# Vector engine prepares each head's masked weights one head ahead in the additive attention layers, with the layer-1 slot tables of TensorE and ScalarE re-timed

A Trainium2 kernel in raw Bass, reviewed for correctness before it was run.

## The reference

~~~python
import numpy as np
import jax
import jax.numpy as jnp
def _softmax(x, axis=-1):
    return jax.nn.softmax(x, axis=axis)
def _gelu(x):
    return jax.nn.gelu(x, approximate=True)
def _silu(x):
    return jax.nn.silu(x)
def _sigmoid(x):
    return jax.nn.sigmoid(x)
def _layernorm(x, axis=-1, eps=1e-05):
    m = jnp.mean(x, axis=axis, keepdims=True)
    v = jnp.var(x, axis=axis, keepdims=True)
    return (x - m) / jnp.sqrt(v + eps)
def _scatter_add(tgt, idx, src, axis=0):
    return tgt.at[idx].add(src)
def _segment_sum(src, seg, n):
    return jax.ops.segment_sum(src, seg, n)
kernel_name = 'mk_adj_preln_d4_adj_r2_964129'
def setup_inputs(seed: int=0):
    np.random.seed(seed)
    _w = jnp.asarray
    def _rec_inputs():
        import jax
        import jax.numpy as jnp
        _gk = jax.random.key(seed)
        x = -0.0005207 + 1.001 * jax.random.normal(jax.random.fold_in(_gk, 1), (8, 1024, 128), jnp.float32)
        _a = jax.random.bernoulli(jax.random.fold_in(_gk, 2), 0.015625, (1024, 1024))
        _a = jnp.logical_or(_a, jnp.swapaxes(_a, -1, -2))
        _a = jnp.logical_or(_a, jnp.eye(1024, dtype=bool))
        adj = _a.astype(jnp.int32)
        return (x, adj)
    x, adj = _rec_inputs()
    def _L0_gnn_setup():
        import jax, jax.numpy as jnp
        import numpy as np
        import math
        CHUNK = 128
        NUM_HEADS = 4
        EPS = 1e-05
        key = jax.random.key(seed)
        ks = jax.random.split(key, 12)
        B, N, F = (4, 1024, 128)
        x = jax.random.normal(ks[0], (B, N, F), dtype=jnp.float32)
        adj_matrix = jax.random.randint(ks[1], (N, N), 0, 2, dtype=jnp.int32)
        s = 1.0 / math.sqrt(F)
        Wq = jax.random.normal(ks[2], (F, F), dtype=jnp.float32) * s
        bq = jnp.zeros((F,), dtype=jnp.float32)
        Wk = jax.random.normal(ks[3], (F, F), dtype=jnp.float32) * s
        bk = jnp.zeros((F,), dtype=jnp.float32)
        Wv = jax.random.normal(ks[4], (F, F), dtype=jnp.float32) * s
        bv = jnp.zeros((F,), dtype=jnp.float32)
        Wo = jax.random.normal(ks[5], (F, F), dtype=jnp.float32) * s
        bo = jnp.zeros((F,), dtype=jnp.float32)
        gamma = jnp.ones((F,), dtype=jnp.float32)
        beta = jnp.zeros((F,), dtype=jnp.float32)
        return {'x': x, 'adj_matrix': adj_matrix, 'Wq': Wq, 'bq': bq, 'Wk': Wk, 'bk': bk, 'Wv': Wv, 'bv': bv, 'Wo': Wo, 'bo': bo, 'gamma': gamma, 'beta': beta}
    _L0_gnn_all = _L0_gnn_setup()
    _L0_gnn_in = {k: v for k, v in _L0_gnn_all.items() if k in ('Wq', 'bq', 'Wk', 'bk', 'Wv', 'bv', 'Wo', 'bo', 'gamma', 'beta')}
    del _L0_gnn_all
    def _L1_gnn_setup():
        import jax, jax.numpy as jnp
        import numpy as np
        ALPHA = 0.2
        MASK_VAL = -9000000000000000.0
        key = jax.random.key(seed)
        k1, k2, k3, k4 = jax.random.split(key, 4)
        B, N, F = (8, 512, 128)
        H, OUT = (4, 128)
        hs = OUT // H
        x = jax.random.normal(k1, (B, N, F), dtype=jnp.float32)
        adj = jax.random.randint(k2, (N, N), 0, 2, dtype=jnp.int32)
        wb = float(np.sqrt(6.0 / (F + hs)))
        ab = float(np.sqrt(6.0 / (H + 2 * hs)))
        W = jax.random.uniform(k3, (H, F, hs), dtype=jnp.float32, minval=-wb, maxval=wb)
        a = jax.random.uniform(k4, (H, 2 * hs), dtype=jnp.float32, minval=-ab, maxval=ab)
        return {'x': x, 'adj': adj, 'W': W, 'a': a}
    _L1_gnn_all = _L1_gnn_setup()
    _L1_gnn_in = {k: v for k, v in _L1_gnn_all.items() if k in ('W', 'a')}
    del _L1_gnn_all
    def _L2_gnn_setup():
        import jax, jax.numpy as jnp
        import numpy as np
        ALPHA = 0.2
        EPS = 1e-06
        key = jax.random.key(seed)
        ks = jax.random.split(key, 8)
        B, N, D, H = (2, 1024, 128, 8)
        dh = D // H
        x = jax.random.normal(ks[0], (B, N, D), dtype=jnp.float32)
        adj = jax.random.randint(ks[1], (N, N), 0, 2, dtype=jnp.int32)
        adj = jnp.maximum(adj, jnp.eye(N, dtype=jnp.int32))
        p = jax.random.uniform(ks[2], (B, N, N), dtype=jnp.float32)
        prior = p / jnp.sum(p, axis=-1, keepdims=True)
        W = jax.random.normal(ks[3], (H, D, dh), dtype=jnp.float32) * (1.0 / np.sqrt(D))
        a_src = jax.random.normal(ks[4], (H, dh), dtype=jnp.float32) * (1.0 / np.sqrt(dh))
        a_dst = jax.random.normal(ks[5], (H, dh), dtype=jnp.float32) * (1.0 / np.sqrt(dh))
        beta_tilde = jnp.ones((), dtype=jnp.float32)
        W_out = jax.random.normal(ks[6], (D, D), dtype=jnp.float32) * (1.0 / np.sqrt(D))
        return {'x': x, 'adj': adj, 'prior': prior, 'W': W, 'a_src': a_src, 'a_dst': a_dst, 'beta_tilde': beta_tilde, 'W_out': W_out}
    _L2_gnn_all = _L2_gnn_setup()
    _L2_gnn_in = {k: v for k, v in _L2_gnn_all.items() if k in ('W', 'a_src', 'a_dst', 'beta_tilde', 'W_out')}
    del _L2_gnn_all
    def _L3_gnn_setup():
        import jax, jax.numpy as jnp
        import numpy as np
        ALPHA = 0.2
        NEG_INF = -1000000000000.0
        key = jax.random.key(seed)
        k1, k2, k3, k4, k5 = jax.random.split(key, 5)
        B, N, C_in, C_out = (8, 1024, 128, 128)
        inp = jax.random.normal(k1, (B, N, C_in), dtype=jnp.float32)
        adj = jax.random.randint(k2, (N, N), 0, 2, dtype=jnp.int32)
        limit = 1.414 * np.sqrt(6.0 / (C_in + C_out))
        W1 = jax.random.uniform(k3, (C_in, C_out), jnp.float32, -limit, limit)
        W2 = jax.random.uniform(k4, (C_in, C_out), jnp.float32, -limit, limit)
        W3 = jax.random.uniform(k5, (C_in, C_out), jnp.float32, -limit, limit)
        return {'inp': inp, 'adj': adj, 'W1': W1, 'W2': W2, 'W3': W3}
    _L3_gnn_all = _L3_gnn_setup()
    _L3_gnn_in = {k: v for k, v in _L3_gnn_all.items() if k in ('W1', 'W2', 'W3')}
    del _L3_gnn_all
    return {'x': x, 'adj': adj, 'L0_gnn_Wq': _L0_gnn_in['Wq'], 'L0_gnn_bq': _L0_gnn_in['bq'], 'L0_gnn_Wk': _L0_gnn_in['Wk'], 'L0_gnn_bk': _L0_gnn_in['bk'], 'L0_gnn_Wv': _L0_gnn_in['Wv'], 'L0_gnn_bv': _L0_gnn_in['bv'], 'L0_gnn_Wo': _L0_gnn_in['Wo'], 'L0_gnn_bo': _L0_gnn_in['bo'], 'L0_gnn_gamma': _L0_gnn_in['gamma'], 'L0_gnn_beta': _L0_gnn_in['beta'], 'L1_gnn_W': _L1_gnn_in['W'], 'L1_gnn_a': _L1_gnn_in['a'], 'L2_gnn_W': _L2_gnn_in['W'], 'L2_gnn_a_src': _L2_gnn_in['a_src'], 'L2_gnn_a_dst': _L2_gnn_in['a_dst'], 'L2_gnn_beta_tilde': _L2_gnn_in['beta_tilde'], 'L2_gnn_W_out': _L2_gnn_in['W_out'], 'L3_gnn_W1': _L3_gnn_in['W1'], 'L3_gnn_W2': _L3_gnn_in['W2'], 'L3_gnn_W3': _L3_gnn_in['W3']}
def reference(x, adj, L0_gnn_Wq, L0_gnn_bq, L0_gnn_Wk, L0_gnn_bk, L0_gnn_Wv, L0_gnn_bv, L0_gnn_Wo, L0_gnn_bo, L0_gnn_gamma, L0_gnn_beta, L1_gnn_W, L1_gnn_a, L2_gnn_W, L2_gnn_a_src, L2_gnn_a_dst, L2_gnn_beta_tilde, L2_gnn_W_out, L3_gnn_W1, L3_gnn_W2, L3_gnn_W3):
    import jax
    import jax.numpy as jnp
    def _L0_gnn_ref(x, adj_matrix, Wq, bq, Wk, bk, Wv, bv, Wo, bo, gamma, beta):
        import jax, jax.numpy as jnp
        import numpy as np
        import math
        CHUNK = 128
        NUM_HEADS = 4
        EPS = 1e-05
        B, N, Fin = x.shape
        H = NUM_HEADS
        Dout = Wq.shape[0]
        Dh = Dout // H
        Nc = N // CHUNK
        q = (x @ Wq.T + bq).reshape(B, N, H, Dh).transpose(0, 2, 1, 3)
        k = (x @ Wk.T + bk).reshape(B, N, H, Dh).transpose(0, 2, 1, 3)
        v = (x @ Wv.T + bv).reshape(B, N, H, Dh).transpose(0, 2, 1, 3)
        kc = k.reshape(B, H, Nc, CHUNK, Dh)
        vc = v.reshape(B, H, Nc, CHUNK, Dh)
        scores = jnp.einsum('bhnd,bhjcd->bhnjc', q, kc) / jnp.sqrt(jnp.asarray(Dh, dtype=q.dtype))
        scores = jnp.clip(scores, -10.0, 10.0)
        mask = adj_matrix.reshape(N, Nc, CHUNK)[None, None]
        scores = jnp.where(mask == 0, jnp.asarray(-10.0, scores.dtype), scores)
        attn = jax.nn.softmax(scores, axis=-1)
        ctx = jnp.einsum('bhnjc,bhjcd->bhnd', attn, vc)
        ctx = ctx.transpose(0, 2, 1, 3).reshape(B, N, Dout)
        out = ctx @ Wo.T + bo
        out = out + x
        mu = jnp.mean(out, axis=-1, keepdims=True)
        var = jnp.mean(jnp.square(out - mu), axis=-1, keepdims=True)
        out = (out - mu) * jax.lax.rsqrt(var + EPS) * gamma + beta
        return out
    def _L1_gnn_ref(x, adj, W, a):
        import jax, jax.numpy as jnp
        import numpy as np
        ALPHA = 0.2
        MASK_VAL = -9000000000000000.0
        B, N, _ = x.shape
        H, _, hs = W.shape
        Wh = jnp.einsum('bnf,hfd->bhnd', x, W)
        a1, a2 = (a[:, :hs], a[:, hs:])
        ei = jnp.einsum('bhnd,hd->bhn', Wh, a1)
        ej = jnp.einsum('bhnd,hd->bhn', Wh, a2)
        e = ei[:, :, :, None] + ej[:, :, None, :]
        e = jnp.where(e > 0, e, ALPHA * e)
        e = jnp.where(adj[None, None] > 0, e, MASK_VAL)
        att = jax.nn.softmax(e, axis=-1)
        h = jnp.einsum('bhij,bhjd->bhid', att, Wh)
        h = h.transpose(0, 2, 1, 3).reshape(B, N, H * hs)
        return jax.nn.elu(h)
    def _L2_gnn_ref(x, adj, prior, W, a_src, a_dst, beta_tilde, W_out):
        import jax, jax.numpy as jnp
        import numpy as np
        ALPHA = 0.2
        EPS = 1e-06
        B, N, D = x.shape
        x_proj = jnp.einsum('bnd,hdf->bhnf', x, W)
        e_src = jnp.einsum('bhnf,hf->bhn', x_proj, a_src)
        e_dst = jnp.einsum('bhnf,hf->bhn', x_proj, a_dst)
        e = jax.nn.leaky_relu(e_src[..., :, None] + e_dst[..., None, :], ALPHA)
        beta = jax.nn.softplus(beta_tilde)
        e = e + (beta * jnp.log(prior + EPS))[:, None, :, :]
        neg_inf = jnp.finfo(e.dtype).min
        e = jnp.where(adj[None, None, :, :] > 0, e, neg_inf)
        attn = jax.nn.softmax(e, axis=-1)
        h = jnp.einsum('bhij,bhjf->bhif', attn, x_proj)
        h = h.transpose(0, 2, 1, 3).reshape(B, N, D)
        return h @ W_out.T
    def _L3_gnn_ref(inp, adj, W1, W2, W3):
        import jax, jax.numpy as jnp
        import numpy as np
        ALPHA = 0.2
        NEG_INF = -1000000000000.0
        h1 = jnp.einsum('bnc,cd->bnd', inp, W1)
        h2 = jnp.einsum('bnc,cd->bnd', inp, W2)
        h3 = jnp.einsum('bnc,cd->bnd', inp, W3)
        e = jnp.einsum('bnd,bmd->bnm', h1, h2)
        e = jax.nn.leaky_relu(e, ALPHA)
        e = jnp.where(adj[None, :, :] > 0, e, NEG_INF)
        attention = jax.nn.softmax(e, axis=-1)
        h_prime = jnp.einsum('bnm,bmd->bnd', attention, h3)
        return jax.nn.relu(h_prime)
    h = jnp.maximum(_layernorm(x, axis=-1), 0.0)
    x = x + _L0_gnn_ref(h, adj, L0_gnn_Wq, L0_gnn_bq, L0_gnn_Wk, L0_gnn_bk, L0_gnn_Wv, L0_gnn_bv, L0_gnn_Wo, L0_gnn_bo, L0_gnn_gamma, L0_gnn_beta)
    h = jnp.maximum(_layernorm(x, axis=-1), 0.0)
    x = x + _L1_gnn_ref(h, adj, L1_gnn_W, L1_gnn_a)
    h = jnp.maximum(_layernorm(x, axis=-1), 0.0)
    x = x + _L2_gnn_ref(h, adj, adj[None], L2_gnn_W, L2_gnn_a_src, L2_gnn_a_dst, L2_gnn_beta_tilde, L2_gnn_W_out)
    h = jnp.maximum(_layernorm(x, axis=-1), 0.0)
    x = x + _L3_gnn_ref(h, adj, L3_gnn_W1, L3_gnn_W2, L3_gnn_W3)
    return x
_drawn_inputs = setup_inputs
def setup_inputs(seed=0):
    import zlib
    import numpy as np
    out = dict(_drawn_inputs(seed))
    spreads = {'L0_gnn_bq': (0.0, 0.8),
     'L0_gnn_bk': (0.0, 2.0),
     'L0_gnn_bv': (0.0, 0.1),
     'L0_gnn_bo': (0.0, 0.354),
     'L0_gnn_gamma': (1.0, 0.2),
     'L0_gnn_beta': (0.0, 0.1)}
    factors = {'L2_gnn_a_src': 2.837}
    for name, (base, spread) in spreads.items():
        noise = np.random.default_rng([zlib.crc32(name.encode()), seed]).standard_normal(out[name].shape)
        drawn = base * np.exp(spread * noise) if base else spread * noise
        out[name] = jnp.asarray(drawn.astype(out[name].dtype))
    for name, factor in factors.items():
        out[name] = (out[name] * factor).astype(out[name].dtype)
    return out
~~~

## The kernel before

This version passed the check below.

Parts that the change does not touch are left out, as marked.

~~~python
from contextlib import ExitStack
import concourse.bass as bass
from concourse import mybir
F32 = mybir.dt.float32
F32R = mybir.dt.float32r
BF16 = mybir.dt.bfloat16
I32 = mybir.dt.int32
F8 = mybir.dt.float8e4
ALU = mybir.AluOpType
ACT = mybir.ActivationFunctionType
AX = mybir.AxisListType
RMAX = bass.bass_isa.ReduceOp.max
RADD = bass.bass_isa.ReduceOp.add
P = 128
B, N, F = 8, 1024, 128
T = N // P
HALF = 512
EPS = 1e-5
CLIP_LO, CLIP_HI = 4.5399929762484854e-05, 22026.465794806718
STEEP = 2.0 ** 60
NEG = -1.0e30
EDGE = 128.0
HEADS = {1: 4, 2: 8}
MAX_SPREAD = 60.0
class Core:
    def __init__(self, nc, ctx):
# ... lines 27 to 30 left out
        self.h = sb("h", [P, 2, T, F], F32)
        self.h_t = sb("h_t", [P, N], F32)
        self.ident = sb("ident", [P, P], F32)
        self.ones = sb("ones", [P, 1], F32)
# ... lines 35 to 47 left out
    def sb(self, name, shape, dt, ctx=None):
        return (ctx or self.ctx).enter_context(self.nc.sbuf_tensor(name, shape, dt))
    def ps(self, name, shape, ctx):
        return ctx.enter_context(self.nc.psum_tensor(name, shape, F32))
    def sem(self, name):
        return self.ctx.enter_context(self.nc.semaphore(name))
class Norm:
# ... lines 55 to 93 left out
    def act_h_t(self, eng, n):
        eng.wait_ge(self.h_turned, self.upto(n))
        eng.activation(self.c.h_t[:, :], self.aux[:, :], ACT.Copy).then_inc(self.h_t_ready, 1)
def wait_apart(c, eng, sem, value):
    eng.wait_ge(sem, value)
# ... lines 99 to 109 left out
def walk_ahead(eng, prepare, stage, tail=lambda: None):
# ... lines 111 to 118 left out
    tail()
def project_nodes(eng, out, h_t, w):
    for t in range(T):
        ins = eng.matmul(out[:, t, :], h_t[:, t * P:(t + 1) * P], w, start=True, stop=True)
    return ins
def project_rows(eng, out, w, h_t):
    for i in range(2):
        ins = eng.matmul(out[:, i * HALF:(i + 1) * HALF], w, h_t[:, i * HALF:(i + 1) * HALF],
                         start=True, stop=True)
    return ins
def layer0(c, x_in, adj_t, w):
    nc = c.nc
    H, DH = 4, F // 4
    STEPS = 2 * T
    COPIES = 4
    STACK = 16 * COPIES * H
    SCALE = float(DH) ** -0.5
    with ExitStack() as ctx:
# ... lines 137 to 156 left out
        late = sb("late", [P, 4, F])
        u = c.h_t[:, 0:HALF].rearrange("p (t f) -> p t f", t=4)
        stats2, moments2 = sb("stats2", [P, 4, 6]), sb("moments2", [P, 4, 2])
        var2, rstd2 = sb("var2", [P, 4]), sb("rstd2", [P, 4])
# ... lines 161 to 276 left out
        def _(pe):
# ... lines 278 to 280 left out
            pe.wait_ge(consts, 1)
            def turn(n, par):
                if not (isinstance(n, int) and n == 0):
                    pe.wait_ge(u_ready, 2 * n - 1)
                nm.pe_turn(pe, n, par)
            def q(n):
                pe.wait_ge(nm.h_t_ready, nm.upto(n))
                project_rows(pe, aux, wq[:, :], c.h_t).then_inc(q_projected, 1)
            def k(n):
                pe.wait_ge(q_split, n + 1)
                project_rows(pe, aux, wk[:, :], c.h_t).then_inc(k_projected, 1)
            def vv(n):
                pe.wait_ge(k_split, n + 1)
                project_nodes(pe, aux_t, c.h_t, wv[:, :]).then_inc(v_projected, 1)
            def prepare(n, par):
                turn(n, par)
                q(n)
                k(n)
# ... lines 299 to 315 left out
            def spread_inverses(b, i):
                half, j = weighed_at(i)
                pe.wait_ge(inverted, 2 * b + half + (2 if i >= 9 else 0))
                pe.matmul(ctx_ps[:, :], spread[:, j, :], inv_sum[:, :], start=True, stop=True).then_inc(inv_spread, 1)
            def values(b, par, i):
                pe.wait_ge(chunk_copied, 16 * b + i + 1)
                pe.wait_ge(chunk_weighed, 16 * b + i + 1)
# ... lines 323 to 337 left out
            def stage(b, par, first, more):
# ... lines 339 to 344 left out
                for i in range(STEPS):
# ... lines 346 to 350 left out
                    if not (first and i == 0):
                        sums(before[0], before[2])
                        values(*before)
                    if more or i + 1 < STEPS:
                        if i + 1 == STEPS:
# ... lines 356 to 360 left out
                    if more:
                        if i == 4:
                            turn(n, 1 - par)
                        elif i == 6:
                            q(n)
# ... lines 366 to 374 left out
            def tail():
                sums(B - 1, STEPS - 1)
                pe.wait_ge(chunk_copied, 16 * B)
                spread_inverses(B, 0)
                values(B - 1, 1, STEPS - 1)
                for i in range(1, 9):
                    if i == 1:
# ... lines 382 to 390 left out
        def _(act):
# ... lines 392 to 394 left out
            act.wait_ge(loaded, 192)
            def h_t(n):
                act.wait_ge(v_projected, n + 1)
                if not (isinstance(n, int) and n == 0):
# ... lines 399 to 408 left out
            def prepare(n, par):
                nm.act_h(act, n, par)
                h_t(n)
                q(n)
                k(n)
# ... lines 414 to 418 left out
                act.wait_ge(bounded, 2)
            def exps(b, i, hp):
                act.wait_ge(s_ready, 32 * b + 2 * i + hp + 65)
                if hp == 0:
# ... lines 423 to 429 left out
            def stage(b, par, first, more):
                n = b + 1
                for i in range(STEPS):
                    if i >= 2:
                        copy_chunk(b, i - 2)
                    elif not first:
                        copy_chunk(b - 1, i + STEPS - 2)
                    exps(b, i, 0)
                    exps(b, i, 1)
                    if more:
                        if i == 3:
# ... lines 441 to 444 left out
                        elif i == 5:
                            h_t(n)
                        elif i == 7:
                            q(n)
# ... lines 449 to 456 left out
        def _(dve):
# ... lines 458 to 532 left out
            def weigh(b, i):
                half, j = weighed_at(i)
                m = 2 * b + half - (0 if i >= 9 else 2)
                dve.wait_ge(inv_spread, 8 * m + j + 1)
                values = chunk[:, j, :]
                dve.tensor_tensor(ctx_sb[:, half, :] if j == 0 else values, values, ctx_ps[:, :],
                                  ALU.mult).then_inc(chunk_weighed, 1)
            def residual(b, par, half):
# ... lines 541 to 617 left out
def additive_layer(c, layer, w):
    nc = c.nc
    H = HEADS[layer]
    DH = F // H
    W1 = DH + 1
    NS = 3 * 2 * W1
    OWN = layer
    SC = T - OWN
    RING = 4
    PER = H // 2
    READS = T // PER
    MID = T // 2
    L = str(layer)
    with ExitStack() as ctx:
# ... lines 632 to 656 left out
        s_dram = c.nc.dram_tensor("s_rows" + L, (2, H, N), F32, kind="Internal").ap()
# ... lines 658 to 693 left out
        def halves(par):
            flat = parts[par][:, :, :, :, :, :].rearrange("p t h q k c -> p (t h q k c)").bitcast(BF16)
            return flat.rearrange("p (n two) -> p n two", two=2)[:, :, 1].rearrange(
                "p (t h q c) -> p t h q c", t=T, h=H, q=3)
        def pieces(slot, b, par, first, more, far, soon, later, opening):
            if first:
                for step, n in opening.get(slot, ()):
                    step(n, n % 2)
                return
            if more:
                for step in soon.get(slot, ()):
                    step(b + 1, 1 - par)
            if far:
                for step in later.get(slot, ()):
                    step(b + 2, par)
        @block.sync
        def _(sp):
# ... lines 711 to 717 left out
            def store_rows(n, par):
                sp.wait_ge(row_ready, n + 2)
                sp.dma_start(s_dram[par], s_row[:, :]).then_inc(row_stored, 16)
            def stage(b, par, first, more, far):
                sp.wait_ge(row_stored, 16 * b + 32)
                for h in range(H):
                    if more and H == 8 and h == H - 1:
                        store_rows(b + 1, 1 - par)
                    wait_apart(c, sp, steep_ready, SC * (H * b + h + 1))
                    sp.wait_ge(own_ready, OWN * (H * b + h + 1))
                    sp.dma_start(s_all[:, h % 2, :], s_dram[par, h, :].partition_broadcast(P)).then_inc(s_loaded[h % 2], 16)
                if more and H == 4:
                    store_rows(b + 1, 1 - par)
            walk_ahead(sp, lambda: store_rows(0, 0), stage)
        @block.gpsimd
        def _(pool):
            def rstd(n):
                if not (isinstance(n, int) and n == 0):
                    pool.wait_ge(nm.h_ready, nm.upto(n) - 1)
                nm.pool_rstd(pool, n)
            def top_all(n):
                wait_apart(c, pool, top_partial, n + 1)
                pool.partition_all_reduce(top[:, :], top_part[:, :], P, RMAX).then_inc(top_ready, 1)
            def prepare():
                rstd(0)
                top_all(0)
                rstd(1)
            def stage(b, par, first, more, far):
                if first:
                    top_all(1)
                if far:
                    rstd(b + 2)
                    top_all(b + 2)
            walk_ahead(pool, prepare, stage)
        @block.tensor
        def _(pe):
            pe.sem_inc(acc_summed, RING * READS)
            pe.wait_ge(loaded, 16 * layer)
            def turn(n, par):
                pe.wait_ge(row_ready, n + 1)
                nm.pe_turn(pe, n, par)
            def values(n, par):
                pe.wait_ge(nm.h_t_ready, nm.upto(n))
                project_nodes(pe, aux_t, c.h_t, wv[:, :]).then_inc(v_projected, 1)
            def columns(n, par):
                pe.wait_ge(wh_ready, n + 1)
                for t in range(T):
                    ins = pe.matmul(aux[:, t * 2 * H:(t + 1) * 2 * H], c.h_t[:, t * P:(t + 1) * P],
                                    wa[:, :, :].rearrange("p k h -> p (k h)"), start=True, stop=True)
                ins.then_inc(sd_projected, 1)
            def rows(n, par):
                pe.wait_ge(sd_ready, n + 1)
                for i in range(2):
                    ins = pe.matmul(aux[0:H, i * HALF:(i + 1) * HALF], wa[:, 0, :],
                                    c.h_t[:, i * HALF:(i + 1) * HALF], start=True, stop=True)
                ins.then_inc(row_projected, 1)
            def prepare():
                for step in (turn, values, columns, rows):
                    step(0, 0)
            if H == 4:
                later = {2: [turn], 4: [values], 5: [columns], 7: [rows]}
                opening = {1: [(turn, 1)], 2: [(values, 1)], 3: [(columns, 1)], 4: [(rows, 1)],
                           6: [(turn, 2)], 7: [(values, 2)], 8: [(columns, 2), (rows, 2)]}
            else:
                later = {6: [turn], 9: [values], 13: [columns], 15: [rows]}
                opening = {1: [(turn, 1)], 3: [(values, 1)], 5: [(columns, 1)], 7: [(rows, 1)],
                           9: [(turn, 2)], 11: [(values, 2)], 13: [(columns, 2)], 15: [(rows, 2)]}
            def bases(b, par):
                for it in range(T):
                    if it >= 2:
                        wait_apart(c, pe, base_ready, T * b + it - 1)
                    for jt in range(T):
                        ins = pe.matmul(post[:, it % 2, 0:H * 3 * W1].rearrange("p (h k c) -> p h k c", h=H, k=3),
                                        c.edge[:, jt, it * P:(it + 1) * P], halves(par)[:, jt, :, :, W1:2 * W1],
                                        start=(jt == 0), stop=(jt == T - 1))
                    ins.then_inc(base_summed, 1)
            def head(b, par, h, its):
                x = H * b + h
                if its[0] == 0:
                    wait_apart(c, pe, g_ready, 2 * x + 2)
                for it in its:
                    k = it // PER
                    if it % PER == 0:
                        wait_apart(c, pe, acc_read, READS * x + k + 1)
                    bank, o = (READS * h + k) % 4, (it % PER) * NS
                    for jt in range(T):
                        ins = pe.matmul(acc[:, bank, o:o + NS], g[:, h % RING, jt, it * P:(it + 1) * P],
                                        halves(par)[:, jt, h, :, :].rearrange("p q c -> p (q c)"),
                                        start=(jt == 0), stop=(jt == T - 1))
                    if it % PER == PER - 1:
                        ins.then_inc(acc_summed, 1)
            def out_turn(b):
                pe.wait_ge(out_ready, b + 1)
                for t in range(T):
                    ins = pe.transpose(post_t[:, t, :], out[:, t, :], c.ident[:, :])
                ins.then_inc(out_turned, 1)
            def out_project(b):
                pe.wait_ge(out_t_ready, b + 1)
                project_nodes(pe, post_t, out_t, w_out[:, :]).then_inc(out_projected, 1)
            def stage(b, par, first, more, far):
                for h in range(H):
                    if h == 0:
                        wait_apart(c, pe, parts_ready, b + 1)
                    head(b, par, h, range(MID))
                    pieces(2 * h + 1, b, par, first, more, far, {}, later, opening)
                    head(b, par, h, range(MID, T))
                    if h == 2:
                        bases(b, par)
                    pieces(2 * h + 2, b, par, first, more, far, {}, later, opening)
                    if layer == 2 and not first:
                        if h == 3:
                            pe.wait_ge(base_ready, T * b + T)
                            out_turn(b - 1)
                        elif h == 4:
                            out_project(b - 1)
            def tail():
                if layer == 2:
                    out_turn(B - 1)
                    out_project(B - 1)
            walk_ahead(pe, prepare, stage, tail)
        @block.scalar
        def _(act):
            act.sem_inc(row_ready, 1)
            act.sem_inc(steep_ready, 2 * SC)
            def copy(out_ap, in_ap, done):
                act.activation(out_ap, in_ap, ACT.Copy).then_inc(done, 1)
            def h(n, par):
                nm.act_h(act, n, par)
            def h_t(n, par):
                nm.act_h_t(act, n)
            def wh_out(n, par):
                act.wait_ge(v_projected, n + 1)
                if not (isinstance(n, int) and n == 0):
                    act.wait_ge(vals_ready, n)
                copy(wh[:, :, :, :].rearrange("p t h d -> p (t h d)"), aux[:, :], wh_ready)
            def row_out(n, par):
                act.wait_ge(row_projected, n + 1)
                act.wait_ge(row_stored, 16 * n + 16)
                copy(s_row[:, :], aux[0:H, :], row_ready)
            def exps(n, par):
                act.wait_ge(z_parts, n + 1)
                prior = {"bias": c.prior[:, 0:1]} if layer == 2 else {}
                act.activation(keyf[:, :, :, 0], dz[:, :, :], ACT.Exp, **prior)
                act.activation(keyf[:, :, :, 1], dz[:, :, :], ACT.Exp, scale=0.2, **prior).then_inc(factors, 1)
            def ratios(n, par):
                if not (isinstance(n, int) and n < 2):
                    act.wait_ge(downs, n - 1)
                act.activation(ratio[par][:, :, :], z_ratio[:, :, :], ACT.Exp).then_inc(ratio_ready, 1)
            def prepare():
                for step in (h, h_t, wh_out, row_out, exps, ratios):
                    step(0, 0)
                h(1, 1)
            if H == 4:
                later = {6: [h], 8: [h_t]}
                soon = {1: [wh_out], 5: [row_out], 6: [exps], 7: [ratios]}
                opening = {2: [(h_t, 1)], 3: [(wh_out, 1)], 5: [(row_out, 1)], 6: [(exps, 1), (h, 2)],
                           7: [(ratios, 1)], 8: [(h_t, 2)]}
            else:
                later = {8: [h], 12: [h_t]}
                soon = {1: [wh_out], 4: [row_out], 7: [exps], 10: [ratios]}
                opening = {2: [(h_t, 1)], 4: [(wh_out, 1)], 8: [(row_out, 1)], 10: [(exps, 1), (h, 2)],
                           11: [(ratios, 1)], 14: [(h_t, 2)]}
            def compare(b, par, h, jt):
                if h == 0 and jt == 0:
                    wait_apart(c, act, d_ready, b + 1)
                act.activation(g[:, h % RING, jt, :], s_all[:, h % 2, :], ACT.Relu,
                               bias=steep_d[par][:, jt, h:h + 1], scale=STEEP, saturate=False).then_inc(steep_ready, 1)
            def neg_exp(b):
                act.wait_ge(neg_ready, b + 1)
                act.activation(neg[:, :, :], neg[:, :, :], ACT.Exp).then_inc(exp_ready, 1)
            def out_t_copy(b):
                act.wait_ge(out_turned, b + 1)
                copy(out_t[:, :], post[:, :, :].rearrange("p a n -> p (a n)"), out_t_ready)
            def stage(b, par, first, more, far):
                for h in range(H):
                    act.wait_ge(s_loaded[h % 2], 16 * (H // 2) * b + 16 * (h // 2) + 16)
                    wait_apart(c, act, acc_summed, READS * (H * b + h + 1))
                    for jt in range(SC):
                        compare(b, par, h, jt)
                        if jt == SC // 2 - 1:
                            pieces(2 * h + 1, b, par, first, more, far, soon, later, opening)
                    pieces(2 * h + 2, b, par, first, more, far, soon, later, opening)
                    if not first:
                        if layer == 1 and h == 3:
                            neg_exp(b - 1)
                        elif layer == 2 and h == 4:
                            out_t_copy(b - 1)
            walk_ahead(act, prepare, stage, lambda: neg_exp(B - 1) if layer == 1 else out_t_copy(B - 1))
        @block.vector
        def _(dve):
            dve.sem_inc(own_ready, 2 * OWN)
            dve.sem_inc(acc_read, (4 // READS) * READS)
            def stats(n, par):
                nm.dve_stats(dve, n)
                if not (isinstance(n, int) and n == 0):
                    dve.wait_ge(nm.offset_done, nm.upto(n) - 1)
                nm.dve_moments(dve, n)
            def sd_out(n, par):
                dve.wait_ge(sd_projected, n + 1)
                dve.tensor_copy(sd[:, :, :, :].rearrange("p t k h -> p (t k h)"), aux[:, 0:T * 2 * H]).then_inc(sd_ready, 1)
                dve.wait_ge(sd_ready, n + 1)
                dve.tensor_reduce(top_part[:, :], sd[:, :, 1, :].rearrange("p t h -> p h t"), AX.X,
                                  ALU.max).then_inc(top_partial, 1)
                dve.tensor_scalar(steep_d[par][:, :, :], sd[:, :, 1, :], STEEP, None, ALU.mult)
                dve.tensor_scalar(minus_d[par][:, :, :], sd[:, :, 1, :], -1.0, None, ALU.mult).then_inc(d_ready, 1)
            def zs(n, par):
                dve.wait_ge(top_ready, n + 1)
                if not (isinstance(n, int) and n == 0):
                    dve.wait_ge(ratio_ready, n)
                all_top = top[:, :].unsqueeze(1).to_broadcast([P, T, H])
                dve.tensor_tensor(z[:, :, :], sd[:, :, 0, :], all_top, ALU.add).then_inc(z_ready, 1)
                dve.tensor_tensor(dz[:, :, :], sd[:, :, 1, :], all_top, ALU.subtract)
                dve.wait_ge(z_ready, n + 1)
                dve.tensor_scalar(z_ratio[:, :, :], z[:, :, :], -0.8, MAX_SPREAD, ALU.mult, ALU.min).then_inc(z_parts, 1)
# ... lines 932 to 960 left out
            if H == 4:
                soon = {2: [zs], 4: [weigh], 5: [rest], 6: [last_rest]}
                later = {1: [stats], 8: [sd_out]}
                opening = {4: [(sd_out, 1)], 5: [(zs, 1), (stats, 2)], 6: [(weigh, 1)], 7: [(rest, 1)],
                           8: [(last_rest, 1), (sd_out, 2)]}
            else:
                soon = {2: [zs], 6: [weigh], 8: [rest], 10: [last_rest]}
                later = {1: [stats], 16: [sd_out]}
                opening = {6: [(sd_out, 1)], 8: [(zs, 1), (stats, 2)], 11: [(weigh, 1)], 13: [(rest, 1)],
                           15: [(last_rest, 1)], 16: [(sd_out, 2)]}
            def own(b, par, h):
                x = H * b + h
                dve.wait_ge(s_loaded[h % 2], 16 * (H // 2) * b + 16 * (h // 2) + 16)
                wait_apart(c, dve, acc_summed, READS * (x + 1))
                for jt in range(SC, T):
                    dve.tensor_scalar(g[:, h % RING, jt, :], s_all[:, h % 2, :], minus_d[par][:, jt, h:h + 1], EDGE,
                                      ALU.is_gt, ALU.mult, saturate=False).then_inc(own_ready, 1)
            def mask(b, h, half):
                x = H * b + h
                if half == 0:
                    dve.wait_ge(steep_ready, SC * x + 2 * SC + MID)
                else:
                    dve.wait_ge(steep_ready, SC * x + 3 * SC)
                    dve.wait_ge(own_ready, OWN * x + 3 * OWN)
                some = slice(MID * half, MID * half + MID)
                both = g[:, h % RING, some, :].rearrange("p t n -> p (t n)").bitcast(I32)
                dve.tensor_tensor(both, both, c.edge[:, some, :].rearrange("p t n -> p (t n)").bitcast(I32),
                                  ALU.bitwise_and).then_inc(g_ready, 1)
            def read_sums(b, par, h):
                for k in range(READS):
                    dve.wait_ge(acc_summed, READS * (H * b + h) + RING * READS + k + 1)
                    dve.tensor_reduce(sums[par][:, h, PER * k:PER * k + PER, :, :].rearrange("p i k c -> p i (k c)"),
                                      acc[:, (READS * h + k) % 4, 0:PER * NS].rearrange("p (i k c) -> p i c k", i=PER, k=3),
                                      AX.X, ALU.add).then_inc(acc_read, 1)
            def read_base(b, its):
                for it in its:
                    dve.wait_ge(base_summed, T * b + it + 1)
                    dve.tensor_reduce(base[:, it, :, :],
                                      post[:, it % 2, 0:H * 3 * W1].rearrange("p (h k c) -> p h c k", h=H, k=3),
                                      AX.X, ALU.add).then_inc(base_ready, 1)
            def combine(b, par):
                dve.wait_ge(acc_read, 4 + READS * H * (b + 1))
                dve.wait_ge(base_ready, T * (b + 1))
                up, low = sums[par][:, :, :, 0, :], sums[par][:, :, :, 1, :]
                dve.tensor_tensor(low, base[:, :, :, :].rearrange("p t h c -> p h t c"), low,
                                  ALU.subtract).then_inc(lows, 1)
                dve.wait_ge(lows, b + 1)
                dve.wait_ge(ratio_ready, b + 1)
                dve.tensor_tensor(low, low, ratio[par][:, :, :].rearrange("p t h -> p h t").unsqueeze(3).to_broadcast(
                    [P, H, T, W1]), ALU.mult).then_inc(downs, 1)
                dve.wait_ge(downs, b + 1)
                dve.tensor_tensor(up, up, low, ALU.add).then_inc(totals, 1)
            def post_a(b, par):
                dve.wait_ge(totals, b + 1)
                dve.reciprocal(inv[:, :, :], sums[par][:, :, :, 0, DH]).then_inc(inverted, 1)
                dve.wait_ge(inverted, b + 1)
                dve.tensor_tensor(out[:, :, :].rearrange("p t (h d) -> p h t d", h=H), sums[par][:, :, :, 0, 0:DH],
                                  inv[:, :, :].unsqueeze(3).to_broadcast([P, H, T, DH]), ALU.mult).then_inc(out_ready, 1)
                if layer == 1:
                    dve.wait_ge(out_ready, b + 1)
                    dve.tensor_scalar(neg[:, :, :], out[:, :, :], 0.0, None, ALU.min).then_inc(neg_ready, 1)
            def post_b(b):
                xb = c.x[:, b, :, :]
                if layer == 1:
                    dve.scalar_tensor_tensor(out=xb, in0=out[:, :, :], scalar=0.0, in1=xb, op0=ALU.max,
                                             op1=ALU.add).then_inc(x_relu, 1)
                    dve.wait_ge(x_relu, b + 1)
                    dve.wait_ge(exp_ready, b + 1)
                    dve.scalar_tensor_tensor(out=xb, in0=neg[:, :, :], scalar=-1.0, in1=xb, op0=ALU.add,
                                             op1=ALU.add).then_inc(x_updated, 1)
                else:
                    dve.wait_ge(out_projected, b + 1)
                    dve.tensor_tensor(xb, xb, post_t, ALU.add).then_inc(x_updated, 1)
                dve.wait_ge(x_updated, b + 1)
            def stage(b, par, first, more, far):
                for h in range(H):
                    own(b, par, h)
                    if h == 3:
                        read_base(b, (0, 1))
                    mask(b, h, 0)
                    if h == 3:
                        read_base(b, (2, 3))
                    if h > 0:
                        read_sums(b, par, h - 1)
                    elif not first:
                        read_sums(b - 1, 1 - par, H - 1)
                    if h == 3:
                        read_base(b, (4, 5))
                    pieces(2 * h + 1, b, par, first, more, far, soon, later, opening)
                    mask(b, h, 1)
                    if h == 3:
                        read_base(b, (6, 7))
                    pieces(2 * h + 2, b, par, first, more, far, soon, later, opening)
                    if not first:
                        if h == 1:
                            combine(b - 1, 1 - par)
                            post_a(b - 1, 1 - par)
                        elif h == (3 if H == 4 else 6):
                            post_b(b - 1)
            def tail():
                read_sums(B - 1, 1, H - 1)
                combine(B - 1, 1)
                post_a(B - 1, 1)
                post_b(B - 1)
            walk_ahead(dve, prepare, stage, tail)
    return sems
def additive_layer_wide(c, layer, w, sems):
    nc = c.nc
    H = HEADS[layer]
    DH = F // H
    STEPS = 5
    L = f"w{layer}"
    free = iter(sems)
    sem = lambda: next(free)
    with ExitStack() as ctx:
        sb = lambda name, shape, dt=F32: c.sb(name + L, shape, dt, ctx)
        wv, w_out, out_t = sb("wv", [P, F]), sb("w_out", [P, F]), sb("out_t", [P, N])
        adj_in = sb("adj_in", [P, 2, N], I32)
        bias = sb("bias", [P, T, N], BF16)
        wh, sd = sb("wh", [P, T, H, DH]), sb("sd", [P, T, 2, H])
        d_row, d_all = sb("d_row", [H, N]), sb("d_all", [P, N])
        z, zt = sb("z", [P, N]), sb("zt", [P, T, P])
        top, leaky_top, shift = sb("top", [P, 1]), sb("leaky_top", [P, 1]), sb("shift", [P, 1])
        total, inv = sb("total", [P, 1]), sb("inv", [P, 1])
        out, neg = sb("out", [P, T, H, DH]), sb("neg", [P, T, F])
        t_ps = c.ps("t_ps" + L, [P, N], ctx)
        o_ps = c.ps("o_ps" + L, [P, HALF], ctx)
        aux = c.ps("aux" + L, [P, N], ctx)
        aux_t = aux[:, :].rearrange("p (t f) -> p t f", t=T)
        d_dram = nc.dram_tensor("d_rows" + L, (H, N), F32, kind="Internal").ap()
        out_f = out[:, :, :, :].rearrange("p t h d -> p t (h d)")
        nm = Norm(c, layer, aux)
        loaded, adj_loaded, adj_used = sem(), sem(), sem()
        v_projected, wh_ready, sd_projected, sd_ready, row_projected, row_ready, row_stored, d_loaded = (
            sem() for _ in range(8))
        shaped, exp_done, turned, copied, pv_done, inverted, out_done = (sem() for _ in range(7))
        end_a, end_b, end_c, x_updated = (sem() for _ in range(4))
        block = ctx.enter_context(nc.Block())
        def graphs(eng, graph, tile):
            with eng.Fori(0, B) as b:
                graph(b, False)
                with eng.Fori(0, H) as h:
                    n = H * b + h
                    for t in range(T):
                        tile(T * n + t, n, h, t)
                graph(b, True)
        @block.sync
        def _(sp):
            sp.sem_inc(row_stored, 16)
            sp.dma_start(wv[:, :], w["wv"]).then_inc(loaded, 16)
# ... lines 1111 to 1133 left out
        def _(pe):
# ... lines 1135 to 1137 left out
            def graph(b, end):
                if not end:
                    pe.wait_ge(x_updated, b + 1)
                    nm.pe_turn(pe, b, 0)
                    pe.wait_ge(nm.h_t_ready, nm.upto(b))
                    project_nodes(pe, aux_t, c.h_t, wv[:, :]).then_inc(v_projected, 1)
                    pe.wait_ge(wh_ready, b + 1)
                    for t in range(T):
                        ins = pe.matmul(aux[:, t * 2 * H:(t + 1) * 2 * H], c.h_t[:, t * P:(t + 1) * P],
                                        c.wa[layer][:, :, :].rearrange("p k h -> p (k h)"), start=True, stop=True)
                    ins.then_inc(sd_projected, 1)
                    pe.wait_ge(sd_ready, b + 1)
                    for i in range(2):
                        ins = pe.matmul(aux[0:H, i * HALF:(i + 1) * HALF], c.wa[layer][:, 1, :],
                                        c.h_t[:, i * HALF:(i + 1) * HALF], start=True, stop=True)
                    ins.then_inc(row_projected, 1)
                elif layer == 2:
# ... lines 1155 to 1262 left out
def layer3(c, x_out, adj, w):
    nc = c.nc
    Q = 4
    with ExitStack() as ctx:
# ... lines 1267 to 1319 left out
        def _(pe):
            pe.wait_ge(loaded, 48)
            pe.matmul(o_ps[:, 0:F], w1_t[:, :], w2_t[:, :], start=True, stop=True).then_inc(w12_projected, 1)
            def turn(n, par):
                if not (isinstance(n, int) and n == 0):
                    pe.wait_ge(q_ready, n)
# ... lines 1326 to 1331 left out
            def prepare(n, par):
                for step in (turn, q_rows):
                    step(n, par)
            table = {4: turn, 6: q_rows}
            def scores(m, par, i):
                if not (isinstance(m, int) and m == 0):
# ... lines 1338 to 1342 left out
            def turn_weights(m, i):
# ... lines 1344 to 1350 left out
                ins.then_inc(turned, 1)
            def values(k, quad, par, some):
                if some == 0:
                    pe.wait_ge(zt_low, Q * k + Q)
# ... lines 1355 to 1368 left out
            def step(b, par, i, first):
# ... lines 1370 to 1372 left out
                if i in (1, 2) and not first:
                    values(2 * b - 1, 1, 1 - par, i - 1)
                elif i in (5, 6):
                    values(2 * b, 0, par, i - 5)
                if not (first and i < 1) and i < T + 1:
                    turn_weights(m - 1, (i + 1) % 2)
# ... lines 1379 to 1388 left out
            def tail():
                turn_weights(T * B - 1, (T + 1) % 2)
                for some in range(2):
                    values(2 * B - 1, 1, 1, some)
                project(2 * B - 1)
            walk(pe, prepare, stage, tail)
        @block.scalar
        def _(act):
            act.wait_ge(w12_projected, 1)
            act.activation(w12[:, :], o_ps[:, 0:F], ACT.Copy).then_inc(w12_ready, 1)
            def h(n, par):
                if not (isinstance(n, int) and n < 2):
                    act.wait_ge(o_ready, 2 * n - 2)
                nm.act_h(act, n, par)
            def h_t(n, par):
                act.wait_ge(nm.h_turned, nm.upto(n))
                act.activation(ht[par][:, :], aux[:, :], ACT.Copy).then_inc(nm.h_t_ready, 1)
# ... lines 1406 to 1408 left out
            def prepare(n, par):
                for step in (h, h_t, q_out):
                    step(n, par)
            table = {2: h, 4: h_t, 6: q_out}
            def exps(m, i):
                act.wait_ge(leaky, m + 1)
                act.wait_ge(shift_ready, m + 1)
# ... lines 1416 to 1433 left out
            def step(b, i, first):
                m = T * b + i
                if i < T:
                    exps(m, i)
                if not (first and i < 1):
                    low_half(m - 1, (i - 1) % T)
# ... lines 1440 to 1458 left out
        def _(dve):
# ... lines 1460 to 1469 left out
            table = {0: stats}
            def mask(m, i):
                a = i % 2
                wait_apart(c, dve, s_ready, m + 1)
# ... lines 1474 to 1493 left out
            def step(b, i, first):
                m = T * b + i
                if i < T:
                    mask(m, i)
                if not (first and i < 1) and i < T + 1:
                    high_half(m - 1, (i - 1) % T)
# ... lines 1500 to 1562 left out
def kernel(**inputs):
# ... lines 1564 to 1569 left out
    args = {k[3:]: nc.dram_tensor(k, v.shape, _mybir.dt.from_np(v.dtype), kind="ExternalInput").ap()
            for k, v in arrays.items()}
    out = nc.dram_tensor("out_x", (B, N, F), F32, kind="ExternalOutput").ap()
# ... lines 1573 to 1575 left out
~~~

## The change

The Vector engine used to build its own part of a head's `g` tiles and mask all of them in the same trip in which TensorE needed them. The change adds `ready`, which does `own` and both `mask` halves of a head, and calls it one head ahead, across the graph boundary too, so that TensorE finds its next operand waiting. The `read_base` calls move behind `read_sums`, around the two `pieces` calls. For four heads, TensorE's `rows` and several of ScalarE's opening steps move to later slots to suit the new order.

~~~diff
--- before.py
+++ after.py
@@ -774,9 +774,9 @@
             def prepare():
                 for step in (turn, values, columns, rows):
                     step(0, 0)
             if H == 4:
-                later = {2: [turn], 4: [values], 5: [columns], 7: [rows]}
+                later = {2: [turn], 4: [values], 5: [columns], 8: [rows]}
                 opening = {1: [(turn, 1)], 2: [(values, 1)], 3: [(columns, 1)], 4: [(rows, 1)],
                            6: [(turn, 2)], 7: [(values, 2)], 8: [(columns, 2), (rows, 2)]}
             else:
                 later = {6: [turn], 9: [values], 13: [columns], 15: [rows]}
@@ -869,10 +869,10 @@
                 h(1, 1)
             if H == 4:
                 later = {6: [h], 8: [h_t]}
                 soon = {1: [wh_out], 5: [row_out], 6: [exps], 7: [ratios]}
-                opening = {2: [(h_t, 1)], 3: [(wh_out, 1)], 5: [(row_out, 1)], 6: [(exps, 1), (h, 2)],
-                           7: [(ratios, 1)], 8: [(h_t, 2)]}
+                opening = {2: [(h_t, 1)], 3: [(wh_out, 1)], 6: [(row_out, 1)],
+                           8: [(exps, 1), (h, 2), (ratios, 1), (h_t, 2)]}
             else:
                 later = {8: [h], 12: [h_t]}
                 soon = {1: [wh_out], 4: [row_out], 7: [exps], 10: [ratios]}
                 opening = {2: [(h_t, 1)], 4: [(wh_out, 1)], 8: [(row_out, 1)], 10: [(exps, 1), (h, 2)],
@@ -1031,27 +1031,32 @@
                 else:
                     dve.wait_ge(out_projected, b + 1)
                     dve.tensor_tensor(xb, xb, post_t, ALU.add).then_inc(x_updated, 1)
                 dve.wait_ge(x_updated, b + 1)
+            def ready(b, par, h):
+                own(b, par, h)
+                mask(b, h, 0)
+                mask(b, h, 1)
             def stage(b, par, first, more, far):
+                if first:
+                    ready(b, par, 0)
                 for h in range(H):
-                    own(b, par, h)
-                    if h == 3:
-                        read_base(b, (0, 1))
-                    mask(b, h, 0)
-                    if h == 3:
-                        read_base(b, (2, 3))
+                    if h + 1 < H:
+                        ready(b, par, h + 1)
+                    elif more:
+                        ready(b + 1, 1 - par, 0)
                     if h > 0:
                         read_sums(b, par, h - 1)
                     elif not first:
                         read_sums(b - 1, 1 - par, H - 1)
                     if h == 3:
-                        read_base(b, (4, 5))
+                        read_base(b, (0, 1))
                     pieces(2 * h + 1, b, par, first, more, far, soon, later, opening)
-                    mask(b, h, 1)
+                    if h == 3:
+                        read_base(b, (2, 3, 4, 5))
+                    pieces(2 * h + 2, b, par, first, more, far, soon, later, opening)
                     if h == 3:
                         read_base(b, (6, 7))
-                    pieces(2 * h + 2, b, par, first, more, far, soon, later, opening)
                     if not first:
                         if h == 1:
                             combine(b - 1, 1 - par)
                             post_a(b - 1, 1 - par)
~~~

## The check

The check is the build for the chip, then a run in the instruction-level simulator with its race detector on. The run must end, and the outputs must be finite and agree with the reference within bounds. The ways it can end:

A. it passes
B. a data race: two accesses to the same memory (SBUF, PSUM or DRAM) that nothing orders, a PSUM bank conflict among them
C. a semaphore race: a wait that different increments can meet, or an increment or clear that is not ordered with a wait and can change what the wait sees
D. deadlock or hang: instructions wait on each other for ever, whether the build finds the cycle, the simulator stops, or the run times out
E. NaN or inf turns up in an output or on the way
F. wrong values: finite, but they differ from the reference by more than the check allows
G. a read of memory that was never written or still holds another tile's data, or an access out of bounds
H. the build refuses the kernel: no space, an operand or instruction that the hardware rules do not allow, or a check of the builder such as low-precision accumulation
I. the chip stops the program with an error

## The review, before the run

**What the new order demands.** Let x be the global head number. `ready(x+1)` now opens Vector trip x. Its second mask waits for `steep_ready >= SC*(x+1) + 3*SC`, so every ScalarE compare of head x+1 must be finished. All ScalarE slots up to 2h+2 come before those compares, and slot 2h+3 sits inside them. None of these slots may therefore need anything that Vector does later in trip x. Nor may they need TensorE work that depends on such a later Vector step. This is the place that deserves the least trust.

**Layer 1, first graph (H=4, SC=7, READS=4).**
- ScalarE slot 2, `h_t(1)`, needs TensorE slot 1. Head 0 runs on the initial `acc_read` of 4. Safe.
- ScalarE slot 3, `wh_out(1)`, needs TensorE slot 2. Safe.
- ScalarE slot 6, `row_out(1)`, needs TensorE slot 4 `rows(1)` and Vector slot 4 `sd_out(1)`. Vector trip 1 needs only compare 2, which comes before slot 6. Safe.
- ScalarE slot 8 is now `[(exps, 1), (h, 2), (ratios, 1), (h_t, 2)]`. `exps(1)` needs `zs(1)` in Vector slot 5, and `h(2)` needs `stats(2)` in the same slot. Both lie in trip 2. Safe.
- `h_t(2)` waits for `nm.h_turned`, which `(turn, 2)` supplies in TensorE opening slot 6.

TensorE slot 6 is `pieces(2 * h + 2, ...)` with h=2, and `if h == 2: bases(b, par)` stands in front of it. `bases` waits at it=2 for `base_ready >= T * b + it - 1`, which is 1. That semaphore gets no initial credit. Only `read_base` raises it, in Vector trip h=3.

Trip 3 now begins with `elif more: ready(b + 1, 1 - par, 0)`, that is head 4. Its first mask needs `steep_ready >= 7*4 + 14 + 4 = 46`. After compares 0 to 3 the count is 14 + 28 = 42. The missing compares belong to ScalarE's next graph, behind slot 8.

The cycle closes:
- ScalarE `h_t(2)` waits for TensorE `turn(2)`.
- `turn(2)` is behind `bases(0)`, which stops at it=2 on `base_ready >= 1`.
- `read_base(0, (0, 1))` is behind `ready(1, 1, 0)` on Vector.
- `ready(1, 1, 0)` waits for 46 on `steep_ready`, behind ScalarE `h_t(2)`.

No other engine can break it. SP can load head 4, because `row_out(1)` ran in slot 6. `own(4)` passes its `acc_summed >= 20`, since head 0 gave 16 + 4. Vector still stops in the first mask.

The old order escaped. Trip 3 needed only head 3's compares before `read_base` 0 to 5, so `bases` finished and `turn(2)` ran while ScalarE stood at slot 8.

**Steady state, layer 1.** `turn(b+2)` is in TensorE slot 2, before `bases`, and `h_t(b+2)` is in ScalarE slot 8, so this cycle is absent. `wh_out` in ScalarE slot 1 needs the previous graph's weighing. That is Vector slot 6 at the latest in the opening, if `weigh` is what raises `vals_ready`; this just fits.

**Layer 2.** `turn(2)` is in slot 9, well after `bases`, and `h_t(2)` is in ScalarE slot 14. This cycle is not there.

**Races.**
- `g` ring: `own` and `compare` both wait for `acc_summed >= READS*(x+1)`, so head x-4 has been read. Safe.
- `s_all`: SP waits for the compares and `own` of head x-2. Safe.
- `steep_d[par]` and `minus_d[par]`: `sd_out(b+2)` follows waits that cover all compares of graph b. Safe.
- `minus_d[1 - par]` is written long before the early `own`, with later same-engine waits such as `z_ready` between them. Safe.
- `post` halves: `base_summed` and `base_ready` still pair each `it`. Safe.
- `acc` banks: `acc_read` counts are unchanged. Safe.
- `g_ready` still rises twice per head from one engine, in order. Safe.

**Shapes, memory, numerics.** No allocation, operand, dtype or arithmetic changes.

Chances: A 5%, B 3%, C 1%, D 88%, E 0.5%, F 1%, G 1%, H 0.3%, I 0.2%.

Forecast: D.

## The result

The version deadlocked.

~~~text
DeadlockException: Deadlock detected!
simulate(): machine quiescent with 7 timeline(s) still parked — deadlock:
  core 0 I-6326: parked on SemWait { wait: SyncWait { sync_type: semaphore, id: 179, ant_name: Some("steep_ready1"), wait_mode: sem_ge_imm, wait_value: Some(49), wait_reg: None }, receive_overhead_ns: 0 }
  core 0 I-6491: parked on SemWait { wait: SyncWait { sync_type: semaphore, id: 167, ant_name: Some("top_partial1"), wait_mode: sem_ge_imm, wait_value: Some(3), wait_reg: None }, receive_overhead_ns: 8 }
  core 0 I-6843: parked on SemWait { wait: SyncWait { sync_type: semaphore, id: 178, ant_name: Some("base_ready1"), wait_mode: sem_ge_imm, wait_value: Some(1), wait_reg: None }, receive_overhead_ns: 12 }
  core 0 I-9244: parked on SemWait { wait: SyncWait { sync_type: semaphore, id: 107, ant_name: Some("h_turned"), wait_mode: sem_ge_imm, wait_value: Some(11), wait_reg: None }, receive_overhead_ns: 8 }
  core 0 I-9247: parked on DeviceAcquire { device: Engine { engine: Activation, component: WAIT_STAGE }, role: OTHER, parts: DeviceParts { mask: 65535, mode: 0 } }
  core 0 I-9888: parked on SemWait { wait: SyncWait { sync_type: semaphore, id: 179, ant_name: Some("steep_ready1"), wait_mode: sem_ge_imm, wait_value: Some(46), wait_reg: None }, receive_overhead_ns: 7 }
  core 0 I-9890: parked on DeviceAcquire { device: Engine { engine: DVE, component: WAIT_STAGE }, role: OTHER, parts: DeviceParts { mask: 65535, mode: 0 } }
  Core 0: ACT waits for PE, PE waits for DVE, DVE waits for ACT.
  The program has branches, so an instruction said to be still to come may never run.
  Core 0: ACT is stuck at I-9244 (Activation, kernel.py:96): h_turned (Sem107) is 10 and must be >= 11. PE I-6911 (Matmult, kernel.py:92) would add 1, but comes 62 instructions after I-6843, where PE is stuck; 17 more instructions would add to it.
  Core 0: PE is stuck at I-6843 (EventSemaphore, just before kernel.py:790): base_ready1 (Sem178) is 0 and must be >= 1. DVE I-9901 (TensorReduce, kernel.py:998) would add 1, but comes 7 instructions after I-9888, where DVE is stuck; 47 more instructions would add to it.
  Core 0: DVE is stuck at I-9888 (TensorTensor, kernel.py:987): steep_ready1 (Sem179) is 42 and must be >= 46. ACT I-9250 (Activation, kernel.py:883) would add 1, but comes 3 instructions after I-9244, where ACT is stuck; 139 more instructions would add to it.
[cut]
~~~

## The repair

A later version passed the same check. Against the failing version:

~~~diff
--- before.py
+++ after.py
@@ -771,19 +771,19 @@
                     ins = pe.matmul(aux[0:H, i * HALF:(i + 1) * HALF], wa[:, 0, :],
                                     c.h_t[:, i * HALF:(i + 1) * HALF], start=True, stop=True)
                 ins.then_inc(row_projected, 1)
             def prepare():
                 for step in (turn, values, columns, rows):
                     step(0, 0)
             if H == 4:
                 later = {2: [turn], 4: [values], 5: [columns], 8: [rows]}
                 opening = {1: [(turn, 1)], 2: [(values, 1)], 3: [(columns, 1)], 4: [(rows, 1)],
-                           6: [(turn, 2)], 7: [(values, 2)], 8: [(columns, 2), (rows, 2)]}
+                           5: [(turn, 2)], 7: [(values, 2)], 8: [(columns, 2), (rows, 2)]}
             else:
                 later = {6: [turn], 9: [values], 13: [columns], 15: [rows]}
                 opening = {1: [(turn, 1)], 3: [(values, 1)], 5: [(columns, 1)], 7: [(rows, 1)],
                            9: [(turn, 2)], 11: [(values, 2)], 13: [(columns, 2)], 15: [(rows, 2)]}
             def bases(b, par):
                 for it in range(T):
                     if it >= 2:
                         wait_apart(c, pe, base_ready, T * b + it - 1)
                     for jt in range(T):
@@ -1034,34 +1034,31 @@
                 dve.wait_ge(x_updated, b + 1)
             def ready(b, par, h):
                 own(b, par, h)
                 mask(b, h, 0)
                 mask(b, h, 1)
             def stage(b, par, first, more, far):
                 if first:
                     ready(b, par, 0)
                 for h in range(H):
-                    if h + 1 < H:
-                        ready(b, par, h + 1)
-                    elif more:
-                        ready(b + 1, 1 - par, 0)
+                    if h != 3:
+                        ready(b, par, h + 1) if h + 1 < H else ready(b + 1, 1 - par, 0) if more else None
                     if h > 0:
                         read_sums(b, par, h - 1)
                     elif not first:
                         read_sums(b - 1, 1 - par, H - 1)
                     if h == 3:
-                        read_base(b, (0, 1))
+                        read_base(b, range(4))
                     pieces(2 * h + 1, b, par, first, more, far, soon, later, opening)
                     if h == 3:
-                        read_base(b, (2, 3, 4, 5))
+                        read_base(b, range(4, T))
+                        ready(b, par, h + 1) if h + 1 < H else ready(b + 1, 1 - par, 0) if more else None
                     pieces(2 * h + 2, b, par, first, more, far, soon, later, opening)
-                    if h == 3:
-                        read_base(b, (6, 7))
                     if not first:
                         if h == 1:
                             combine(b - 1, 1 - par)
                             post_a(b - 1, 1 - par)
                         elif h == (3 if H == 4 else 6):
                             post_b(b - 1)
             def tail():
                 read_sums(B - 1, 1, H - 1)
                 combine(B - 1, 1)
~~~

## Which parts matter

Each of these was run through the same check:

- only the part of the repair at lines 780 to 780 (from `6: [(turn, 2)], 7: [(values, 2)], 8: [(columns, 2), (rows, 2)]}`) of the failing version: deadlocked, as before
- only the part of the repair at lines 1043 to 1046 (from `if h + 1 < H:`) of the failing version: deadlocked, as before
- only the part of the repair at lines 1052 to 1058 (from `read_base(b, (0, 1))`) of the failing version: deadlocked, as before
- the repair without its part at lines 780 to 780 (from `6: [(turn, 2)], 7: [(values, 2)], 8: [(columns, 2), (rows, 2)]}`) of the failing version: passed the check
- the repair without its part at lines 1043 to 1046 (from `if h + 1 < H:`) of the failing version: deadlocked, as before
- the repair without its part at lines 1052 to 1058 (from `read_base(b, (0, 1))`) of the failing version: deadlocked, as before

## Why

**The fault.** In the Vector engine's `stage`, the change puts `ready(b + 1, 1 - par, 0)` at the top of trip h=3, in front of `read_base(b, (0, 1))`. That makes the reads of the base sums depend on ScalarE's compares of the next graph's first head. The cycle closes in layer 1, in the opening graph (b=0, SC=7, H=4).

**Code order on each engine:**
- TensorE, trip 2: `bases(b, par)` stands before `pieces(2 * h + 2, ...)`, which is slot 6 with `(turn, 2)`. Inside `bases`, it=2 waits for `base_ready >= 1`.
- Vector, trip 3: the masks of head 4 stand before `read_base`, the only place that raises `base_ready`.
- ScalarE: slot 8, which holds `(h_t, 2)`, stands after the compares of head 3 and before those of head 4.

**Who waits for whom:**
- ScalarE waits in `h_t(2)` on `h_turned` (10, needs 11), which TensorE's `turn(2)` would supply.
- TensorE has not reached `turn(2)`; it waits in `bases` on `base_ready` (0, needs 1).
- Vector has not reached `read_base`; it waits in head 4's first mask for 7·4 + 14 + 4 = 46 on `steep_ready`. The credit of 14 and four heads of 7 compares give 42.

These are the tool's three stuck lines, value for value.

**The repair.** The two Vector parts are one move. At h=3, `ready` leaves the top of the trip and comes after `read_sums`, all of `read_base` and slot 7. `bases` then finishes without needing any compare of head 4, so `turn(2)` runs even where it stays in slot 6. This removes the cycle; it does not silence the check.

Each half alone deadlocked. The part at 1043–1046 alone never prepares the head after h=3. The part at 1052–1058 alone keeps the early call and adds a second one.

Line 780, which moves `(turn, 2)` to slot 5, is neither needed nor enough for the cure: the repair without it passed, and that line alone deadlocked. By the code, a second cycle lies behind the first. After compare jt=2 of head 4, ScalarE reaches `wh_out(2)` in slot 1 of graph 1, which needs `values(2)`. That is TensorE opening slot 7, still behind `bases(0)`. Three compares give 45, still below 46. This fits the deadlock of the repair without 1043–1046, but no message of that run is printed.

**Layer 2.** By the same counting the failing order would hang there too (not run; layer 1 stops first). ScalarE opening slot 8 holds `(row_out, 1)`, before head 4's compares. It needs `(rows, 1)` in TensorE slot 7, behind `bases`. `read_base` is behind `ready(b, par, 4)`, which needs 6·4 + 12 + 4 = 40, against 12 + 24 = 36. The repair's test `h != 3` covers both layers.

**Not tied to the fault.** The passing version keeps TensorE's `8: [rows]` and ScalarE's re-timed opening slots.

**Not settled.** No run separates the regrouping of the `read_base` calls from the move of `ready`. No run shows where the partial repairs stopped.

## On a chip

Yes: the same semaphores and in-order streams would stop on a chip, and the run would end in an execution timeout. This rests on the code and on the Trainium skill: its hang-debugging page names an unsatisfiable set of semaphore waits as a cause of hangs, and its TensorE page says that only weight loads are pulled ahead, while ScalarE and VectorE are strict FIFO.

## The review in hindsight

The forecast and the cycle were right. The deciding step was to write down what `ready(x+1)` demands of ScalarE, then to set `bases` before slot 6 on TensorE against `ready` before `read_base` on Vector, with 42 against 46. The tool printed the same three waits and numbers.

The search was not complete. On layer 2 the review says "`h_t(2)` is in ScalarE slot 14. This cycle is not there." It tested only the `turn`/`h_t` pair, not the rule stated at its start. Applied to the opening table, that rule shows `8: [(row_out, 1)]` waiting for TensorE's `7: [(rows, 1)]`, which is behind `bases`: 36 against 40 on `steep_ready` (not run).

The remark that `wh_out` in slot 1 "just fits" looked at `vals_ready` alone. It did not follow `v_projected`. In the opening graph that semaphore comes from `(values, 2)` in TensorE slot 7, also behind `bases`. Had this been seen, moving `turn(2)` ahead of `bases` would have been known not to be enough, as the run of line 780 alone shows.

## What to carry to other kernels

When one engine's work is moved a step ahead, list everything that now sits behind its new waits, and ask whether those waits can be met without any of it. Follow each wait through the other engines' program order, including small side reads such as `read_base` that free a ping-pong buffer. Count the opening trips and every table variant apart from the steady state, since their slots differ. After finding one cycle, look for another behind it before proposing to move a single slot.
